# A change to a kernel

A Trainium2 kernel in raw Bass. Each change is traced through the code before it is run; then its result is given, and at the end why.

## The inputs

From the reference program:

~~~python
kernel_name = 'mk_lm_tower_d1_tok_ids256_r4_776bfb'
~~~

The reference program's inputs, by name, type and shape:

~~~text
x: int32 [2, 2048]
L0_tok_token_W: float32 [128, 64]
L0_tok_pe: float32 [128, 64]
L0_attn_ln1_g: float32 [64]
L0_attn_ln1_b: float32 [64]
L0_attn_qkv_w: float32 [64, 192]
L0_attn_qkv_b: float32 [192]
L0_attn_bias_table: float32 [1023]
L0_attn_scale: float32 []
L0_attn_proj_w: float32 [64, 64]
L0_attn_proj_b: float32 [64]
L0_attn_ln2_g: float32 [64]
L0_attn_ln2_b: float32 [64]
L0_ffn_Wg: float32 [64, 8]
L0_ffn_bg: float32 [8]
L0_ffn_bias: float32 [8]
L0_ffn_W1: float32 [8, 64, 128]
L0_ffn_b1: float32 [8, 128]
L0_ffn_W2: float32 [8, 128, 64]
L0_ffn_b2: float32 [8, 64]
~~~

## The kernel

This version passes the check below. Parts that the changes do not touch are left out, as marked.

~~~python
from contextlib import ExitStack
import concourse.bass as bass
from concourse import mybir
F32 = mybir.dt.float32
F16 = mybir.dt.float16
BF16 = mybir.dt.bfloat16
I32 = mybir.dt.int32
U32 = mybir.dt.uint32
ALU = mybir.AluOpType
ACT = mybir.ActivationFunctionType
AX = mybir.AxisListType
P = 128
VOCAB = 128
D = 64
SEQS, LEN = 2, 2048
ROWS = LEN // P
TABLE = 1023
FIRST = LEN // 2
SEP_ID, PAD_ID = 13, 1
# ... lines 20 to 25 stand in the diff
HSCALE = 32.0
YSCALE = HSCALE * XSCALE
TOE = 1408
TOE_FLAT = TOE - 1024
NQ = 4
HALF = NQ * P
JBLK = FIRST // P
FIRST_BLOCK = (0, 2, 6, 10, 14)
SIZE = (2, 4, 4, 4, 4)
# ... lines 35 to 41 stand in the diff
IDS = 257
W1W = EXPERTS * HID + EXPERTS
C_G2, C_B2, C_PB, C_GB, C_SC = 3 * D, 4 * D, 5 * D, 6 * D, 6 * D + 2 * EXPERTS
VECS = C_SC + 1
C_PROJ, C_G1, C_B1 = 3 * D, 4 * D, 4 * D + 1
QW = 4 * D + 2
def build(nc, x, token_w, vecs, qkv, bias_table, w1g, w2b1, b2, out):
    ids_dram = nc.dram_tensor("ids_scratch", (SEQS, LEN), BF16, kind="Internal").ap()
    with ExitStack() as ctx:
        def sb(name, shape, dt=F32):
            return ctx.enter_context(nc.sbuf_tensor(name, shape, dt))
        def sem(name):
            return ctx.enter_context(nc.semaphore(name))
        bank = [ctx.enter_context(nc.psum_tensor(f"bank{i}", [P, 512], F32)) for i in range(8)]
        iota_row = sb("iota_row", [P, P])
        iota_h = sb("iota_h", [P, P], F16)
        iota_p = sb("iota_p", [P, 1])
        ident = sb("ident", [P, P])
        ident_h = sb("ident_h", [P, P], F16)
# ... lines 61 to 66 stand in the diff
        is_sep = sb("is_sep", [ROWS, P])
# ... lines 68 to 86 stand in the diff
        qkv_sb = sb("qkv_sb", [D + 1, QW])
        gb_sum = sb("gb_sum", [P, EXPERTS])
# ... lines 89 to 95 left out
        b2_row = sb("b2_row", [1, EXPERTS * D])
        b2_rest = sb("b2_rest", [1, EXPERTS * D])
        b2_part = sb("b2_part", [1, 3, EXPERTS * D], BF16)
        b2_k = sb("b2_k", [3, EXPERTS * D], BF16)
# ... lines 100 to 102 left out
        vy = sb("vy", [P, 3, D])
        vstat = sb("vstat", [P, 3, 6])
        vmv = sb("vmv", [P, 3, 2])
        vvar = sb("vvar", [P, 3])
        vrs = sb("vrs", [P, 3])
        hvT = sb("hvT", [D + 1, IDS])
        qT = sb("qT", [D, IDS])
        kT = sb("kT", [D, IDS])
        vT = sb("vT", [D, IDS])
        vp = sb("vp", [P, 3, D + 1])
# ... lines 113 to 115 left out
        vh_skip = sb("vh_skip", [1, D + 1])
        v_sel = sb("v_sel", [8, 8, D + 1])
        cnt_late = sb("cnt_late", [P, SEQS])
# ... lines 119 to 127 stand in the diff
        eg = sb("eg", [P, GW])
        eg_hi = sb("eg_hi", [P, GW], F16)
# ... lines 130 to 133 left out
        sk_a = sb("sk_a", [P, 8])
        sk_p = sb("sk_p", [P, 8])
# ... lines 136 to 168 left out
        fin_part = sb("fin_part", [P, 3, 3, D], BF16)
        looked = sb("looked", [P, SEQS, 8, D])
# ... lines 171 to 177 stand in the diff
        s_ident = sem("s_ident")
        s_ids = sem("s_ids")
# ... lines 180 to 195 stand in the diff
        s_hl = sem("s_hl")
        s_hT = sem("s_hT")
        s_hTsb = sem("s_hTsb")
        s_qkv = sem("s_qkv")
        s_qsb = sem("s_qsb")
        s_ksb = sem("s_ksb")
        s_vproj = sem("s_vproj")
        s_vp = sem("s_vp")
# ... lines 204 to 212 left out
        s_b2p = sem("s_b2p")
        s_m = sem("s_m")
        s_a = sem("s_a")
        s_asb = sem("s_asb")
        s_p = sem("s_p")
        s_sk = sem("s_sk")
        s_skp = sem("s_skp")
# ... lines 220 to 232 left out
        s_lgread = sem("s_lgread")
# ... lines 234 to 275 left out
            def link(self, ins):
                self.n += 1
                ins.then_inc(self.s, 1)
                self.eng.wait_ge(self.s, self.n)
        block = ctx.enter_context(nc.Block())
# ... lines 281 to 294 stand in the diff
            sp.wait_ge(s_b2p, 1)
            sp.dma_start(b2_k[:], b2_part[:]).then_inc(loads["b2_k"], 16)
            stores = 0
            def store(dst, src):
                sp.dma_start(dst, src).then_inc(s_out, 16)
# ... lines 300 to 302 left out
            for u in range(1, UNITS):
                sp.wait_ge(s_fin, u + 1)
# ... lines 305 to 312 left out
                if u == 3:
                    for s in range(SEQS):
                        sp.wait_ge(s_looked, s + 1)
                        store(out[s, 0:FIRST, :].rearrange("(n p) d -> p n d", p=P), looked[:, s, :, :])
                    sp.wait_ge(s_looked, 3)
                    store(out[1, FIRST:FIRST + 1, :], looked1[:])
                    stores += 3
            sp.wait_ge(s_out, 16 * stores)
        @block.gpsimd
        def _(pool):
# ... lines 323 to 326 left out
            pool.iota(iota_p[:], [[0, 1]], base=0, channel_multiplier=1,
                      allow_small_or_imprecise_dtypes=True).then_inc(s_const, 1)
# ... lines 329 to 343 stand in the diff
                link(pool.tensor_copy(dst(1), left))
                link(pool.tensor_tensor(left, left, dst(1), ALU.subtract))
# ... lines 346 to 351 stand in the diff
                pool.wait_ge(loads["w2"], 16)
                pool.tensor_scalar(b1_col[:], w2_sb[:, EXPERTS * D:], HSCALE, 0.0, ALU.mult, ALU.add)
                pool.wait_ge(loads["w1"], 16)
                link(pool.tensor_scalar(w1_sb[:], w1_sb[:], XSCALE, 0.0, ALU.mult, ALU.add))
                link(pool.tensor_copy(w1_hi[:], w1_sb[:]))
                pool.tensor_tensor(w1_lo[:], w1_sb[:], w1_hi[:], ALU.subtract).then_inc(s_w1s, 1)
            def table_values():
                pool.wait_ge(s_vp, 2)
# ... lines 360 to 366 stand in the diff
                pool.wait_ge(loads["w2"], 16)
                w2 = w2_sb[:, 0:EXPERTS * D]
# ... lines 369 to 374 stand in the diff
            def rsqrt2(g):
                pool.wait_ge(s_var2, g + 1)
                pool.tensor_tensor(rs2[:, 0:SIZE[g]], var2[:, 0:SIZE[g]], neghalf[:, 0:SIZE[g]], ALU.pow).then_inc(s_rs2, 1)
            def fin_parts(step):
                src = fin_all[:, 0:3, :]
# ... lines 380 to 387 left out
                    link(pool.tensor_tensor(rest3, rest3, fin_part[:, 1], ALU.subtract))
                else:
# ... lines 390 to 396 stand in the diff
            rsqrt2(3); low(2, 5); low(2, 6); low(2, 7); fin_parts(0); fin_parts(1); fin_parts(2)
            fin_parts(3); rsqrt1(4); low(3, 0); low(3, 1); fin_parts(4); rsqrt2(4); low(3, 2); low(3, 3)
            low(3, 4); low(3, 5); low(3, 6); low(3, 7); low(4, 0); low(4, 1); low(4, 2); low(4, 4)
# ... lines 400 to 415 stand in the diff
                act.wait_ge(s_onet, s + 1)
                act.activation(oneh_junk[:, FIRST * s:FIRST * (s + 1) + s], oneh_t[:, LEN * s + FIRST:LEN * (s + 1) + s],
                               ACT.Copy, accum_out=cnt_late[:, s:s + 1]).then_inc(s_cntlate, 1)
            def read_v():
                act.wait_ge(s_qkv, 3)
                act.copy(vT[:], bank[5][0:D, 0:IDS]).then_inc(s_qsb, 1)
            def pair_exps():
                act.wait_ge(s_gmax, 1)
                for n, (a, b) in enumerate(((S0, S1), (S1, SK), (SK, GW))):
                    act.activation(eg[:, a:b], bank[6][:, a:b], ACT.Exp, bias=gmax[:, n:n + 1]).then_inc(s_eg, 1)
            def read_turned_exps():
                act.wait_ge(s_egT, 1)
                act.copy(egT[:, 0:2, :], bank[3][:, 0:2 * P].rearrange("p (s d) -> p s d", d=P))
                act.copy(egT[0:1, 2, :], bank[3][0:1, 2 * P:3 * P]).then_inc(s_egTsb, 1)
            def squares(g):
                act.wait_ge(s_u, g + 1)
                if g >= 1:
                    act.wait_ge(s_var1, g)
                act.activation(usq[:, 0:SIZE[g], :], bank[3][:, 0:SIZE[g] * (D + 1)].rearrange("p (b d) -> p b d", d=D + 1),
                               ACT.Square).then_inc(s_usq, 1)
            def score_tile(t):
                act.wait_ge(s_a, t + 1)
                if t >= 2:
                    act.wait_ge(s_p, t - 1)
                act.copy(a_sb[:, t % 2, :], bank[A_BANK[t]][:, :]).then_inc(s_asb, 1)
            def read_turned(g):
                act.wait_ge(s_xT, g + 1)
                if g >= 2:
                    act.wait_ge(s_z, EXPERTS * (g - 1))
                act.copy(xT[:, g % 2, 0:P * SIZE[g]], bank5h[:, 0:P * SIZE[g]]).then_inc(s_xTsb, 1)
            def hidden(k, e):
# ... lines 447 to 460 left out
            def choice_exp(g):
                act.wait_ge(s_gd, g + 1)
                act.activation(ge[:, 0:SIZE[g]], gd[:, 0:SIZE[g]], ACT.Exp).then_inc(s_ge, 1)
            def read_look(n):
                act.wait_ge(s_look, n + 1)
                if n < 2:
# ... lines 467 to 475 stand in the diff
            hidden(2, 2); score_tile(3); hidden(2, 3); hidden(2, 4); hidden(2, 5); hidden(2, 6)
            hidden(2, 7); read_turned(3); squares(4); hidden(3, 0); hidden(3, 1); hidden(3, 2)
# ... lines 478 to 482 left out
        def _(dve):
# ... lines 484 to 486 left out
            dve.wait_ge(s_const, 1)
            dve.tensor_scalar(ident_b[:], iota_row[:], iota_p[:, 0:1], None, ALU.is_equal)
            dve.tensor_copy(iota_h[:], iota_row[:])
            dve.tensor_scalar(pmask[:], iota_p[:], 1.0, None, ALU.min).then_inc(s_ident, 1)
            dve.tensor_scalar(ident[:], iota_row[:], iota_p[:, 0:1], None, ALU.is_equal)
            dve.tensor_scalar(ident_h[:], iota_row[:], iota_p[:, 0:1], None, ALU.is_equal).then_inc(s_ident, 1)
            dve.wait_ge(loads["ids"], 16)
            link(dve.tensor_copy(ids_f[:], ids_i[:]))
            dve.tensor_scalar(is_sep[:], ids_f[:, 0, :], float(SEP_ID), float(SKIP_ID - PAD_ID), ALU.is_equal, ALU.mult)
            link(dve.tensor_scalar(is_pad[:], ids_f[:, 1, :], float(PAD_ID), None, ALU.is_equal))
# ... lines 497 to 505 stand in the diff
            def row_stats(src, stats, means, var, n, mul, add, signal):
# ... lines 507 to 512 left out
                dve.tensor_scalar(var[:], means[:, :, 1], mul, add, ALU.mult, ALU.add).then_inc(signal, 1)
            def centre(dst, src, means, n):
# ... lines 515 to 562 stand in the diff
            def read_counts():
                dve.wait_ge(s_cnt, 1)
# ... lines 565 to 590 stand in the diff
                    ins = dve.tensor_reduce(gmax[:, n:n + 1], bank[6][:, a:b], AX.X, ALU.max)
                link(ins)
# ... lines 593 to 599 stand in the diff
                link(dve.tensor_reduce(vsum[:], vp[:, :, 0:D], AX.X, ALU.add))
                link(dve.tensor_scalar(vmean[:], vsum[:], 1.0 / D, None, ALU.mult))
                dve.tensor_tensor(vp[:, :, 0:D], vp[:, :, 0:D], vmean[:].unsqueeze(2).to_broadcast([P, 3, D]),
                                  ALU.subtract).then_inc(s_vp, 1)
            def split_exps():
# ... lines 605 to 618 stand in the diff
                dve.wait_ge(s_asb, t + 1)
                dve.scalar_tensor_tensor(pT[:, t, :], bank[M_BANK[t]][:, :], flat_w[:, s, half:half + 1],
                                         a_sb[:, t % 2, :], ALU.add, ALU.mult).then_inc(s_p, 1)
# ... lines 622 to 626 left out
            def rows_a(g):
                m = SIZE[g]
                dve.wait_ge(s_usq, g + 1)
                dve.tensor_scalar(deps[:, 0:m], usq[:, 0:m, D], EPS, None, ALU.mult)
                link(dve.tensor_reduce(uss[:, 0:m], usq[:, 0:m, 0:D], AX.X, ALU.add))
                dve.scalar_tensor_tensor(var1[:, 0:m], uss[:, 0:m], 1.0 / D, deps[:, 0:m], ALU.mult, ALU.add).then_inc(s_var1, 1)
            def rows_b(g):
                m, u, h, hg = parts_of(g)
                dve.wait_ge(s_rs1, g + 1)
                link(rescale(on[:, 0:m], u[:, :, 0:D], rs1[:, 0:m], m))
                link(dve.tensor_tensor(og[:, 0:m], on[:, 0:m], bcast(vec[:, C_G2:C_G2 + D], [P, m, D], 1), ALU.mult))
                dve.tensor_tensor(hg, og[:, 0:m], h, ALU.add).then_inc(s_h2, 1)
            def rows_b2(g):
                m, u, h, hg = parts_of(g)
                dve.wait_ge(s_h2, g + 1)
                row_stats(hg, stat, mv[:, 0:m], var2[:, 0:m], m, 1.0 / (XSCALE * XSCALE), EPS / (XSCALE * XSCALE), s_var2)
                link(centre(xc[:, 0:m], hg, mv[:, 0:m], m))
# ... lines 644 to 666 left out
            def choose_b(g):
# ... lines 668 to 678 left out
            def weigh(n):
                u, i = unit_of(n)
                dve.wait_ge(s_y, n + 1)
                dve.tensor_tensor(prod[:, n % 2], bank[Y_BANK[n % 2]][:, :].rearrange("p (e d) -> p e d", d=D),
                                  comb[:, u % 2, i, :].unsqueeze(2).to_broadcast([P, EXPERTS, D]),
                                  ALU.mult).then_inc(s_prod, 1)
            def gather(n):
# ... lines 686 to 688 left out
                if i == SIZE[u] - 1:
                    bs = slice(FIRST_BLOCK[u], n + 1)
# ... lines 691 to 702 stand in the diff
            def low(k, e):
                n = EXPERTS * k + e
                dve.wait_ge(s_hid, n + 1)
                if k >= 2:
# ... lines 707 to 717 stand in the diff
            rows_b(4); rows_b2(4); weigh(7); gather(7); rows_c(4); weigh(8); gather(8); weigh(9)
# ... lines 719 to 722 left out
        def _(pe_):
            mm = pe_.matmul
            pe_.wait_ge(s_ident, 1)
            pe_.wait_ge(s_ids, 1)
            for s in range(SEQS):
# ... lines 728 to 767 stand in the diff
                                 start=(j == 0 and part == 0), stop=(j == js - 1 and part == 1))
                if j1 >= js:
                    ins.then_inc(s_m, 1)
            def scores(t):
                s, half = tile_s(t)
                if t == 0:
                    pe_.wait_ge(s_egs, 1)
                    pe_.wait_ge(s_skrow, 1)
# ... lines 776 to 782 stand in the diff
                ins = mm(dst, eg_lo[:, P * s:P * s + P], oneh_t[:, q0:q0 + HALF], start=False, stop=(s == 0))
                if s:
# ... lines 785 to 800 stand in the diff
                for i in range(2 * NQ):
# ... lines 802 to 809 left out
            def skip_turn():
                pe_.wait_ge(s_skp, 1)
                pe_.transpose(bank[1][0:8, 0:P], sk_p[:], ident[:]).then_inc(s_skT, 1)
# ... lines 813 to 826 left out
            def attended(b, i):
# ... lines 828 to 839 left out
                if s:
# ... lines 841 to 852 stand in the diff
                for s in range(SEQS):
                    pe_.transpose(bank[3][:, P * s:P * s + P], eg[:, P * s:P * s + P], ident[:])
                pe_.transpose(bank[3][0:1, 2 * P:3 * P], eg[:, SK - 1:SK], ident[:]).then_inc(s_egT, 1)
            def embed(g):
# ... lines 857 to 863 stand in the diff
                    embedded(FIRST_BLOCK[g] + i, i)
            def attend(b, n):
# ... lines 866 to 870 left out
                if i + n == SIZE[g]:
# ... lines 872 to 883 stand in the diff
                ins.then_inc(s_xT, 1)
            def gate(g):
# ... lines 886 to 891 left out
            def first_layer(k, e):
# ... lines 893 to 898 left out
                if n < 2:
                    pe_.wait_ge(*((s_idcol, 1), (s_skTsb, 1))[n])
# ... lines 901 to 905 left out
            def second_layer(n):
# ... lines 907 to 938 left out
            def look_up(n):
# ... lines 940 to 945 stand in the diff
                    for i in range(FIRST // P):
                        ins = look(bank[5][:, D * i:D * i + D], n, LEN * n + P * i, P, P * i)
# ... lines 948 to 960 stand in the diff
            first_layer(2, 2); second_layer(2); second_layer(3); first_layer(2, 3); first_layer(2, 4)
# ... lines 962 to 970 left out
def kernel(**inputs):
# ... lines 972 to 976 left out
    table = a["attn_bias_table"]
    w1 = a["ffn_W1"].transpose(1, 0, 2).reshape(D, -1)
    w1 = _np.concatenate([w1, a["ffn_Wg"]], 1)
# ... lines 980 to 1003 left out
~~~

## The check

Each version is built for the chip and then run in the instruction-level simulator with its race detector on. The run must end, and the outputs must be finite and agree with the reference within bounds. A version can fail by a data race, a semaphore race, a deadlock, NaN or inf, wrong values, a read of memory that it has not written, or a refusal by the build. The simulator fills memory that was never written with NaN and refuses most reads of bytes that still belong to an earlier tile.

## Change 1, to the kernel above

~~~diff
--- before.py
+++ after.py
@@ -20,6 +20,7 @@
 SKIP_ID = 128
 EXPERTS, HID = 8, 128
 EPS = 1e-5
+LN_ESCALE = 15 * 0.6931471805599453
 ABSENT = -1e30
 ESCALE = 32768.0
 XSCALE = 64.0
@@ -35,7 +36,6 @@
 UNITS = len(SIZE)
 BLOCKS = sum(SIZE)
 MAXB = max(SIZE)
-BY_POOL = 3
 HSLOTS = 6
 S0, S1, SK = 0, 128, 257
 GW = 386
@@ -61,6 +61,7 @@
         ident_b = sb("ident_b", [P, P], BF16)
         ones_h = sb("ones_h", [P, 1], F16)
         ones_b = sb("ones_b", [P, P], BF16)
+        ones_f = sb("ones_f", [1, P])
         neghalf = sb("neghalf", [P, 8])
         ids_i = sb("ids_i", [ROWS, SEQS, P], I32)
         ids_f = sb("ids_f", [ROWS, SEQS, P])
@@ -68,19 +69,22 @@
         is_pad = sb("is_pad", [ROWS, P])
         ids_b = sb("ids_b", [ROWS, SEQS, P], BF16)
         id_col = sb("id_col", [P, SEQS * ROWS])
+        id_colh = sb("id_colh", [P, SEQS * ROWS], F16)
         oneh_j = sb("oneh_j", [P, SEQS * JBLK, P], F16)
         skip_j = sb("skip_j", [P, ROWS], F16)
         ids_all = sb("ids_all", [P, SEQS * LEN + 1], BF16)
         oneh_t = sb("oneh_t", [P, SEQS * LEN + 1], F16)
         oneh_junk = sb("oneh_junk", [P, LEN + 1], F16)
         skip_row = sb("skip_row", [1, LEN + 1], F16)
-        table_all = sb("table_all", [P, TABLE])
+        table_part = sb("table_part", [P, 8])
         hankel = sb("hankel", [P, 1024])
-        tmax = sb("tmax", [P, 2])
+        efull = sb("efull", [P, 1024])
+        tmax = sb("tmax", [P, 1])
+        ntop = sb("ntop", [1, 1])
         nbmax = sb("nbmax", [P, 1])
         toe_hi = sb("toe_hi", [P, TOE], F16)
         toe_lo = sb("toe_lo", [P, TOE], F16)
-        flat = sb("flat", [P, 1])
+        flat = efull[:, 0:1]
         w_tok = sb("w_tok", [P, D])
         vec = sb("vec", [P, VECS])
         hv = vec[:, 0:3 * D].rearrange("p (s d) -> p s d", d=D)
@@ -119,9 +123,10 @@
         cnt = sb("cnt", [P, SEQS, 2])
         cnt_half = sb("cnt_half", [P, SEQS, 3])
         skc = sb("skc", [P, ROWS])
-        sk_half = sb("sk_half", [P, 3])
+        sk_suf = sb("sk_suf", [P, ROWS])
         flat_w = sb("flat_w", [P, SEQS, 2])
-        sk_flat = sb("sk_flat", [P, 2])
+        sk_flat = sb("sk_flat", [P, JBLK])
+        sk_w = sb("sk_w", [P, JBLK])
         absent = sb("absent", [P, 3])
         absent_d = sb("absent_d", [P, IDS], BF16)
         gmax = sb("gmax", [P, 3])
@@ -171,7 +176,8 @@
         looked1 = sb("looked1", [1, D])
         rest = sb("rest", [P, 3 * D])
         loads = {n: sem("ld_" + n) for n in (
-            "ids", "table", "hankel", "scratch", "ids_all", "w_tok", "vecs", "qkv", "w1", "w2", "b2", "b2_k")}
+            "ids", "table", "hankel", "scratch", "ids_late", "ids_early", "w_tok", "hv", "vecs", "qkv", "w1", "w2",
+            "b2", "b2_k")}
         s_const = sem("s_const")
         s_dve = sem("s_dve")
         s_pool = sem("s_pool")
@@ -180,16 +186,20 @@
         s_idT = sem("s_idT")
         s_idcol = sem("s_idcol")
         s_onej = sem("s_onej")
-        s_onejp = sem("s_onejp")
         s_cnt = sem("s_cnt")
         s_cntread = sem("s_cntread")
         s_cntlate = sem("s_cntlate")
         s_absent = sem("s_absent")
         s_onet = sem("s_onet")
         s_skrow = sem("s_skrow")
+        s_tmax = sem("s_tmax")
+        s_tmaxT = sem("s_tmaxT")
+        s_ntop = sem("s_ntop")
+        s_ntops = sem("s_ntops")
         s_nbmax = sem("s_nbmax")
         s_expb = sem("s_expb")
         s_toe = sem("s_toe")
+        s_flat = sem("s_flat")
         s_hv = sem("s_hv")
         s_vvar = sem("s_vvar")
         s_vrs = sem("s_vrs")
@@ -281,14 +291,14 @@
         @block.sync
         def _(sp):
             sp.dma_start(ids_i[:], x.rearrange("s (r p) -> r s p", p=P)).then_inc(loads["ids"], 16)
-            sp.dma_start(vec[:], vecs.partition_broadcast(P)).then_inc(loads["vecs"], 16)
-            sp.dma_start(table_all[:], bias_table[0:TABLE].partition_broadcast(P)).then_inc(loads["table"], 16)
+            sp.dma_start(table_part[:], bias_table[0:1024].rearrange("(p c) -> p c", c=8)).then_inc(loads["table"], 16)
+            sp.dma_start(hankel[:], bass.AP(bias_table.tensor, 0, [[1, P], [1, 1024]])).then_inc(loads["hankel"], 16)
             sp.wait_ge(s_ids, 1)
             sp.dma_start(ids_dram.rearrange("s (r p) -> r s p", p=P), ids_b[:]).then_inc(loads["scratch"], 16)
-            sp.dma_start(hankel[:], bass.AP(bias_table.tensor, 0, [[1, P], [1, 1024]])).then_inc(loads["hankel"], 16)
             sp.wait_ge(loads["scratch"], 16)
-            sp.dma_start(ids_all[:, 0:SEQS * LEN],
-                         ids_dram.rearrange("s n -> (s n)").partition_broadcast(P)).then_inc(loads["ids_all"], 16)
+            ids_by_seq = ids_all[:, 0:SEQS * LEN].rearrange("p (s n) -> p s n", n=LEN)
+            sp.dma_start(ids_by_seq[:, :, FIRST:], ids_dram[:, FIRST:].partition_broadcast(P)).then_inc(loads["ids_late"], 16)
+            sp.dma_start(ids_by_seq[:, :, 0:FIRST], ids_dram[:, 0:FIRST].partition_broadcast(P)).then_inc(loads["ids_early"], 16)
             sp.dma_start(w1_sb[:], w1g).then_inc(loads["w1"], 16)
             sp.dma_start(b2_row[:], b2).then_inc(loads["b2"], 16)
             sp.dma_start(w2_sb[:], w2b1).then_inc(loads["w2"], 16)
@@ -329,15 +339,15 @@
             pool.memset(neghalf[:], -0.5)
             pool.memset(vp[:], 1.0)
             pool.memset(ones_h[:], 1.0)
+            pool.memset(ones_f[:], 1.0)
             pool.memset(ones_b[:], 1.0).then_inc(s_const, 1)
             pool.wait_ge(s_const, 2)
-            for n in range(2):
-                pool.wait_ge(s_vvar, n + 1)
-                pool.tensor_tensor(vrs[:], vvar[:], neghalf[:, 0:3], ALU.pow).then_inc(s_vrs, 1)
-            pool.wait_ge(s_idcol, 1)
-            pool.wait_ge(s_ident, 1)
-            for c in range(BY_POOL):
-                pool.tensor_scalar(oneh_j[:, c, :], iota_h[:], id_col[:, c:c + 1], 0.0, ALU.is_equal, ALU.add).then_inc(s_onejp, 1)
+            pool.wait_ge(s_vvar, 1)
+            pool.tensor_tensor(vrs[:], vvar[:], neghalf[:, 0:3], ALU.pow).then_inc(s_vrs, 1)
+            pool.wait_ge(s_expb, 1)
+            pool.tensor_copy(toe_hi[:, 0:TOE_FLAT], toe_hi[:, TOE_FLAT:TOE_FLAT + 1].to_broadcast([P, TOE_FLAT]))
+            pool.wait_ge(s_toe, 1)
+            pool.tensor_copy(toe_lo[:, 0:TOE_FLAT], toe_lo[:, TOE_FLAT:TOE_FLAT + 1].to_broadcast([P, TOE_FLAT])).then_inc(s_flat, 1)
             def parts(src, dst, left):
                 link(pool.tensor_copy(dst(0), src))
                 link(pool.tensor_tensor(left, src, dst(0), ALU.subtract))
@@ -346,6 +356,7 @@
                 return pool.tensor_copy(dst(2), left)
             rest3 = rest[:].rearrange("p (s d) -> p s d", d=D)
             pool.wait_ge(s_hv, 1)
+            pool.wait_ge(loads["vecs"], 16)
             link(pool.tensor_tensor(hb[:], hv, bcast(vec[:, C_B2:C_B2 + D], [P, 3, D], 1), ALU.add))
             parts(hb[:], lambda i: h_part[:, i], rest3).then_inc(s_hb, 1)
             def w1_parts():
@@ -360,7 +371,7 @@
                 pool.wait_ge(s_absent, 1)
                 for s in range(SEQS):
                     pool.tensor_scalar(vh[:, s, :], vp[:, s, :], cnt_half[:, s, 2:3], 0.0, ALU.mult, ALU.add)
-                link(pool.tensor_scalar(vh_skip[:], vp[0:1, 2, :], sk_half[0:1, 2:3], 0.0, ALU.mult, ALU.add))
+                link(pool.tensor_scalar(vh_skip[:], vp[0:1, 2, :], sk_suf[0:1, 0:1], 0.0, ALU.mult, ALU.add))
                 pool.tensor_tensor(v_sel[:], ident[0:8, 0:8].unsqueeze(2).to_broadcast([8, 8, D + 1]),
                                    bcast(vp[0:8, 2, :], [8, 8, D + 1], 1), ALU.mult).then_inc(s_vh, 1)
             def w2_parts():
@@ -369,6 +380,14 @@
                 link(pool.tensor_scalar(w2, w2, XSCALE, 0.0, ALU.mult, ALU.add))
                 link(pool.tensor_copy(w2_hi[:], w2))
                 pool.tensor_tensor(w2_lo[:], w2, w2_hi[:], ALU.subtract).then_inc(s_w2s, 1)
+            def bias_parts():
+                pool.wait_ge(loads["b2"], 16)
+                link(pool.tensor_scalar(b2_row[:], b2_row[:], YSCALE, 0.0, ALU.mult, ALU.add))
+                link(pool.tensor_copy(b2_part[:, 0], b2_row[:]))
+                link(pool.tensor_tensor(b2_rest[:], b2_row[:], b2_part[:, 0], ALU.subtract))
+                link(pool.tensor_copy(b2_part[:, 1], b2_rest[:]))
+                link(pool.tensor_tensor(b2_rest[:], b2_rest[:], b2_part[:, 1], ALU.subtract))
+                pool.tensor_copy(b2_part[:, 2], b2_rest[:]).then_inc(s_b2p, 1)
             def rsqrt1(g):
                 pool.wait_ge(s_var1, g + 1)
                 pool.tensor_tensor(rs1[:, 0:SIZE[g]], var1[:, 0:SIZE[g]], neghalf[:, 0:SIZE[g]], ALU.pow).then_inc(s_rs1, 1)
@@ -390,7 +409,7 @@
                     pool.tensor_copy(fin_part[:, 2], rest3).then_inc(s_fpart, 1)
             def low(k, e):
                 low_part(pool, k, e).then_inc(s_lo_p, 1)
-            w1_parts(); table_values(); rsqrt1(0); rsqrt2(0); w2_parts(); rsqrt1(1); low(0, 0)
+            w1_parts(); table_values(); bias_parts(); rsqrt1(0); rsqrt2(0); w2_parts(); rsqrt1(1); low(0, 0)
             low(0, 1); low(0, 2); rsqrt2(1); low(0, 3); low(0, 4); low(0, 5); rsqrt1(2); low(0, 6)
             low(0, 7); low(1, 0); low(1, 1); rsqrt2(2); low(1, 2); low(1, 3); low(1, 4); low(1, 5)
             rsqrt1(3); low(1, 6); low(1, 7); low(2, 0); low(2, 1); low(2, 2); low(2, 3); low(2, 4)
@@ -400,16 +419,24 @@
             low(4, 6); low(4, 7)
         @block.scalar
         def _(act):
+            act.dma_start(vec[:, 0:3 * D], vecs[0:3 * D].partition_broadcast(P)).then_inc(loads["hv"], 16)
             act.dma_start(w_tok[:], token_w).then_inc(loads["w_tok"], 16)
             act.dma_start(qkv_sb[:], qkv).then_inc(loads["qkv"], 16)
+            act.dma_start(vec[:, 3 * D:], vecs[3 * D:].partition_broadcast(P)).then_inc(loads["vecs"], 16)
             act.preload_act_table(ACT.Exp)
+            def table_exps(part):
+                cols = slice(HALF * part, HALF * (part + 1))
+                src = hankel[:, HALF * (1 - part):HALF * (2 - part)][:, ::-1]
+                act.activation(toe_hi[:, TOE_FLAT + HALF * part:TOE_FLAT + HALF * (part + 1)], src, ACT.Exp, bias=nbmax[:, 0:1])
+                act.activation(efull[:, cols], src, ACT.Exp, bias=nbmax[:, 0:1]).then_inc(s_expb, 1)
+            act.wait_ge(loads["hankel"], 16)
+            act.wait_ge(s_nbmax, 1)
+            table_exps(0)
             act.wait_ge(s_hT, 1)
             act.wait_ge(loads["qkv"], 16)
             act.activation(hvT[0:D, :], bank[2][0:D, 0:IDS], ACT.Identity, bias=qkv_sb[0:D, C_B1:C_B1 + 1],
                            scale=qkv_sb[0:D, C_G1:C_G1 + 1]).then_inc(s_hTsb, 1)
-            act.wait_ge(loads["hankel"], 16)
-            act.wait_ge(s_nbmax, 1)
-            act.activation(hankel[:], hankel[:], ACT.Exp, bias=nbmax[:, 0:1]).then_inc(s_expb, 1)
+            table_exps(1)
             act.wait_ge(s_qkv, 1)
             act.copy(qT[:], bank[3][0:D, 0:IDS]).then_inc(s_qsb, 1)
             def count_late(s):
@@ -467,9 +494,9 @@
                     act.copy(looked[:, n, :, :], bank[5][:, :].rearrange("p (n d) -> p n d", d=D)).then_inc(s_looked, 1)
                 else:
                     act.copy(looked1[:], bank[5][0:1, 0:D]).then_inc(s_looked, 1)
-            count_late(0); count_late(1); read_v(); pair_exps(); read_turned_exps(); squares(0)
-            score_tile(0); read_turned(0); choice_exp(0); squares(1); hidden(0, 0); hidden(0, 1)
-            hidden(0, 2); hidden(0, 3); score_tile(1); hidden(0, 4); hidden(0, 5); squares(2)
+            read_v(); count_late(0); count_late(1); pair_exps(); read_turned_exps(); squares(0)
+            score_tile(0); score_tile(1); read_turned(0); choice_exp(0); squares(1); hidden(0, 0); hidden(0, 1)
+            hidden(0, 2); hidden(0, 3); hidden(0, 4); hidden(0, 5); squares(2)
             read_turned(1); hidden(0, 6); hidden(0, 7); choice_exp(1); score_tile(2); hidden(1, 0)
             hidden(1, 1); hidden(1, 2); hidden(1, 3); hidden(1, 4); hidden(1, 5); squares(3)
             read_turned(2); hidden(1, 6); hidden(1, 7); hidden(2, 0); hidden(2, 1); choice_exp(2)
@@ -497,9 +524,11 @@
             link(dve.tensor_tensor(is_pad[:], is_pad[:], is_sep[:], ALU.mult))
             dve.tensor_copy(ids_b[:, 0, :], ids_f[:, 0, :])
             dve.tensor_tensor(ids_b[:, 1, :], ids_f[:, 1, :], is_pad[:], ALU.add).then_inc(s_ids, 1)
+            dve.wait_ge(loads["table"], 16)
+            dve.tensor_reduce(tmax[:], table_part[:], AX.X, ALU.max).then_inc(s_tmax, 1)
             dve.wait_ge(s_ident, 1)
             dve.wait_ge(loads["w_tok"], 16)
-            dve.wait_ge(loads["vecs"], 16)
+            dve.wait_ge(loads["hv"], 16)
             dve.scalar_tensor_tensor(hv[:, 0, :], w_tok[:], pmask[:, 0:1], hv[:, 0, :], ALU.mult, ALU.add)
             dve.scalar_tensor_tensor(hv[:, 1, :], w_tok[:], pmask[:, 0:1], hv[:, 1, :], ALU.mult, ALU.add).then_inc(s_hv, 1)
             dve.wait_ge(s_hv, 1)
@@ -515,48 +544,53 @@
                 return dve.tensor_tensor(dst, src, means[:, :, 0].unsqueeze(2).to_broadcast([P, n, D]), ALU.subtract)
             def rescale(dst, src, rs, n):
                 return dve.tensor_tensor(dst, src, rs[:].unsqueeze(2).to_broadcast([P, n, D]), ALU.mult)
-            row_stats(hv, vstat, vmv, vvar, 3, 1.0, EPS, s_vvar)
-            link(centre(vy[:], hv, vmv, 3))
+            for i in range(3):
+                ins = dve.bn_stats(vstat[:, i, :], hv[:, i, :])
+            dve.wait_ge(s_tmaxT, 1)
+            dve.tensor_reduce(ntop[:], bank[1][0:1, 0:P], AX.X, ALU.max, negate=True).then_inc(s_ntop, 1)
+            link(ins)
+            for i in range(3):
+                ins = dve.bn_aggr(vmv[:, i, :], vstat[:, i, :])
+            link(ins)
+            dve.tensor_scalar(vvar[:], vmv[:, :, 1], 1.0 + EPS, EPS * EPS, ALU.mult, ALU.add).then_inc(s_vvar, 1)
+            dve.wait_ge(s_ntops, 1)
+            dve.tensor_scalar(nbmax[:], bank[1][:, P:P + 1], LN_ESCALE, None, ALU.add).then_inc(s_nbmax, 1)
             dve.wait_ge(s_idT, 1)
             dve.tensor_copy(id_col[:], bank[0].bitcast(BF16)[:, 0:2 * ROWS]).then_inc(s_idcol, 1)
             dve.wait_ge(s_idcol, 1)
-            dve.wait_ge(loads["table"], 16)
-            dve.tensor_reduce(tmax[:, 0:1], table_all[:, 0:512], AX.X, ALU.max)
-            dve.wait_ge(s_vrs, 1)
-            link(rescale(vy[:], vy[:], vrs, 3))
-            row_stats(vy, vstat, vmv, vvar, 3, 1.0, EPS, s_vvar)
-            link(centre(vy[:], vy[:], vmv, 3))
-            link(dve.tensor_reduce(tmax[:, 1:2], table_all[:, 512:TABLE], AX.X, ALU.max))
-            dve.wait_ge(s_vrs, 2)
-            rescale(vy[:], vy[:], vrs, 3).then_inc(s_hl, 1)
-            link(dve.tensor_reduce(nbmax[:], tmax[:], AX.X, ALU.max))
-            dve.tensor_scalar(nbmax[:], nbmax[:], -1.0, None, ALU.mult).then_inc(s_nbmax, 1)
-            dve.tensor_scalar(skip_j[:], id_col[:, ROWS:2 * ROWS], float(SKIP_ID), None, ALU.is_equal)
-            def one_hot_rows():
-                for c in range(BY_POOL, SEQS * JBLK):
+            def one_hot_rows(c0, c1):
+                for c in range(c0, c1):
                     col = c // JBLK * ROWS + c % JBLK
                     ins = dve.tensor_scalar(oneh_j[:, c, :], iota_h[:], id_col[:, col:col + 1], None, ALU.is_equal)
                 ins.then_inc(s_onej, 1)
+            def spread_values():
+                dve.wait_ge(s_vrs, 1)
+                for i in range(3):
+                    ins = dve.tensor_scalar(vy[:, i, :], hv[:, i, :], vmv[:, i, 0:1], vrs[:, i:i + 1], ALU.subtract, ALU.mult)
+                ins.then_inc(s_hl, 1)
+            def skip_blocks():
+                dve.tensor_scalar(skip_j[:], id_col[:, ROWS:2 * ROWS], float(SKIP_ID), None, ALU.is_equal).then_inc(s_onej, 1)
             def one_hot_cols(a, b):
                 return dve.tensor_scalar(oneh_t[:, a:b], ids_all[:, a:b], iota_p[:, 0:1], None, ALU.is_equal)
             def late_one_hots():
-                dve.wait_ge(loads["ids_all"], 16)
+                dve.wait_ge(loads["ids_late"], 16)
                 link(dve.tensor_copy(ids_all[:, SEQS * LEN:], ids_all[:, LEN + FIRST:LEN + FIRST + 1]))
                 link(dve.memset(ids_all[:, LEN + FIRST:LEN + FIRST + 1], float(SKIP_ID)))
                 for s in range(SEQS):
                     one_hot_cols(LEN * s + FIRST, LEN * (s + 1) + s).then_inc(s_onet, 1)
             def early_one_hots():
+                dve.wait_ge(loads["ids_early"], 16)
                 for s in range(SEQS):
                     one_hot_cols(LEN * s, LEN * s + FIRST)
+                dve.tensor_scalar(skip_row[:, 0:FIRST], ids_all[0:1, LEN:LEN + FIRST], float(SKIP_ID), None,
+                                  ALU.is_equal).then_inc(s_skrow, 1)
+                dve.wait_ge(loads["vecs"], 16)
                 link(dve.tensor_tensor(gb_sum[:], vec[:, C_GB:C_GB + EXPERTS], vec[:, C_GB + EXPERTS:C_SC], ALU.add))
-            def toeplitz():
-                dve.wait_ge(s_expb, 1)
-                link(dve.tensor_scalar(toe_hi[:, TOE_FLAT:TOE], hankel[:, ::-1], ESCALE, None, ALU.mult))
-                link(dve.scalar_tensor_tensor(toe_lo[:, TOE_FLAT:TOE], hankel[:, ::-1], ESCALE, toe_hi[:, TOE_FLAT:TOE],
-                                              ALU.mult, ALU.subtract))
-            def toeplitz_flat():
-                dve.tensor_copy(toe_hi[:, 0:TOE_FLAT], toe_hi[:, TOE_FLAT:TOE_FLAT + 1].to_broadcast([P, TOE_FLAT]))
-                dve.tensor_copy(toe_lo[:, 0:TOE_FLAT], toe_lo[:, TOE_FLAT:TOE_FLAT + 1].to_broadcast([P, TOE_FLAT])).then_inc(s_toe, 1)
+            def toeplitz_low(part):
+                cols = slice(TOE_FLAT + HALF * part, TOE_FLAT + HALF * (part + 1))
+                dve.wait_ge(s_expb, part + 1)
+                dve.tensor_tensor(toe_lo[:, cols], efull[:, HALF * part:HALF * (part + 1)], toe_hi[:, cols],
+                                  ALU.subtract).then_inc(s_toe, 1)
             def read_k():
                 dve.wait_ge(s_qkv, 2)
                 dve.tensor_copy(kT[:], bank[4][0:D, 0:IDS]).then_inc(s_ksb, 1)
@@ -565,26 +599,24 @@
                 dve.tensor_copy(cnt[:].rearrange("p s c -> p (s c)"), bank[1][:, 0:4])
                 dve.tensor_copy(skc[:], bank[1][:, 8:8 + ROWS]).then_inc(s_cntread, 1)
                 dve.wait_ge(s_cntread, 1)
-                dve.tensor_reduce(sk_half[:, 0:1], skc[:, NQ:ROWS], AX.X, ALU.add)
-                dve.tensor_reduce(sk_half[:, 1:2], skc[:, 2 * NQ:ROWS], AX.X, ALU.add)
-                dve.tensor_reduce(sk_half[:, 2:3], skc[:], AX.X, ALU.add)
+                link(dve.tensor_tensor_scan(sk_suf[:, ::-1], skc[:, ::-1], skc[:, ::-1], 0.0, ALU.add, ALU.bypass))
+                dve.tensor_scalar(sk_flat[:], sk_suf[:, 1:1 + JBLK], flat, None, ALU.mult)
             def penalties():
                 dve.wait_ge(s_cntlate, SEQS)
                 dve.tensor_copy(cnt_half[:, :, 1], cnt_late[:])
                 link(dve.tensor_tensor(cnt_half[:, :, 0], cnt[:, :, 1], cnt_late[:], ALU.add))
                 link(dve.tensor_tensor(cnt_half[:, :, 2], cnt[:, :, 0], cnt_half[:, :, 0], ALU.add))
                 dve.tensor_scalar(absent[:, 0:2], cnt_half[:, :, 2], 0.0, ABSENT, ALU.is_equal, ALU.mult)
-                link(dve.tensor_scalar(absent[:, 2:3], sk_half[:, 2:3], 0.0, ABSENT, ALU.is_equal, ALU.mult))
+                link(dve.tensor_scalar(absent[:, 2:3], sk_suf[:, 0:1], 0.0, ABSENT, ALU.is_equal, ALU.mult))
                 dve.tensor_scalar(absent_d[:, 0:P], ident[:], absent[:, 0:1], None, ALU.mult)
                 dve.tensor_scalar(absent_d[:, P:2 * P], ident[:], absent[:, 1:2], None, ALU.mult)
                 dve.tensor_scalar(absent_d[:, 2 * P:2 * P + 1], ident[:, 0:1], absent[:, 2:3], None, ALU.mult).then_inc(s_absent, 1)
             def skip_columns():
-                dve.tensor_scalar(skip_row[:], ids_all[0:1, LEN:], float(SKIP_ID), None, ALU.is_equal).then_inc(s_skrow, 1)
+                dve.tensor_scalar(skip_row[:, FIRST:], ids_all[0:1, LEN + FIRST:], float(SKIP_ID), None,
+                                  ALU.is_equal).then_inc(s_skrow, 1)
             def flat_weights():
                 dve.wait_ge(s_toe, 1)
-                link(dve.tensor_tensor(flat[:], toe_hi[:, 0:1], toe_lo[:, 0:1], ALU.add))
-                dve.tensor_scalar(flat_w[:], cnt_half[:, :, 0:2], flat[:, 0:1], None, ALU.mult)
-                dve.tensor_scalar(sk_flat[:], sk_half[:, 0:2], flat[:, 0:1], None, ALU.mult)
+                dve.tensor_scalar(flat_w[:], cnt_half[:, :, 0:2], flat, None, ALU.mult)
             def row_maxima():
                 dve.wait_ge(s_g, 1)
                 for n, (a, b) in enumerate(((S0, S1), (S1, SK), (SK, GW))):
@@ -593,7 +625,8 @@
                 dve.tensor_scalar(gmax[:], gmax[:], -1.0, None, ALU.mult).then_inc(s_gmax, 1)
             def values():
                 dve.wait_ge(s_vproj, 1)
-                dve.scalar_tensor_tensor(vp[:, :, 0:D], bank[2][:, 0:3 * D].rearrange("p (s d) -> p s d", d=D),
+                dve.wait_ge(loads["vecs"], 16)
+                dve.scalar_tensor_tensor(vp[:, :, 0:D], bank[4][:, 0:3 * D].rearrange("p (s d) -> p s d", d=D),
                                          vec[:, C_SC:C_SC + 1], bcast(vec[:, C_PB:C_PB + D], [P, 3, D], 1),
                                          ALU.mult, ALU.add).then_inc(s_vp, 1)
                 dve.wait_ge(s_vp, 1)
@@ -605,14 +638,6 @@
                 dve.wait_ge(s_eg, 3)
                 link(dve.tensor_scalar(eg_hi[:], eg[:], ESCALE, None, ALU.mult))
                 dve.scalar_tensor_tensor(eg_lo[:], eg[:], ESCALE, eg_hi[:], ALU.mult, ALU.subtract).then_inc(s_egs, 1)
-            def bias_parts():
-                dve.wait_ge(loads["b2"], 16)
-                link(dve.tensor_scalar(b2_row[:], b2_row[:], YSCALE, None, ALU.mult))
-                link(dve.tensor_copy(b2_part[:, 0], b2_row[:]))
-                link(dve.tensor_tensor(b2_rest[:], b2_row[:], b2_part[:, 0], ALU.subtract))
-                link(dve.tensor_copy(b2_part[:, 1], b2_rest[:]))
-                link(dve.tensor_tensor(b2_rest[:], b2_rest[:], b2_part[:, 1], ALU.subtract))
-                dve.tensor_copy(b2_part[:, 2], b2_rest[:]).then_inc(s_b2p, 1)
             def key_part(t):
                 s, half = tile_s(t)
                 dve.wait_ge(s_m, t + 1)
@@ -691,12 +716,9 @@
                     dve.tensor_tensor(fin_all[:, bs, :], acc[:, 0:SIZE[u]], h_all[:, bs, :], ALU.add).then_inc(s_fin, 1)
             def skip_key():
                 dve.wait_ge(s_sk, 1)
-                link(dve.tensor_copy(sk_a[:], bank[1][:, 8:16]))
-                for half in range(2):
-                    q = slice(NQ * half, NQ * half + NQ)
-                    ins = dve.scalar_tensor_tensor(sk_p[:, q], bank[1][:, q], sk_flat[:, half:half + 1], sk_a[:, q],
-                                                   ALU.add, ALU.mult)
-                ins.then_inc(s_skp, 1)
+                dve.tensor_copy(sk_a[:], bank[1][:, 8:16])
+                link(dve.tensor_tensor(sk_w[:], bank[1][:, 0:JBLK], sk_flat[:], ALU.add))
+                dve.tensor_tensor(sk_p[:], sk_w[:], sk_a[:], ALU.mult).then_inc(s_skp, 1)
             def skip_key_rows():
                 dve.wait_ge(s_skT, 1)
                 dve.tensor_copy(sk_pT[:], bank[1][0:8, 0:P]).then_inc(s_skTsb, 1)
@@ -707,11 +729,12 @@
                     dve.wait_ge(s_y, FIRST_BLOCK[k - 1])
                 link(dve.tensor_copy(hid_hi[:, k % 2, e, 0:P * SIZE[k]], hid[:, n % HSLOTS, 0:P * SIZE[k]]))
                 low_part(dve, k, e).then_inc(s_lo_d, 1)
-            one_hot_rows(); late_one_hots(); toeplitz(); toeplitz_flat(); read_k(); read_counts()
-            penalties(); early_one_hots(); values(); flat_weights(); row_maxima(); skip_columns()
-            bias_parts(); split_exps(); rows_a(0); rows_b(0); rows_b2(0); skip_key(); rows_c(0)
-            key_part(0); skip_key_rows(); choose_a(0); choose_b(0); rows_a(1); rows_b(1); rows_b2(1)
-            key_part(1); rows_c(1); rows_a(2); choose_a(1); rows_b(2); rows_b2(2); weigh(0); key_part(2)
+            one_hot_rows(JBLK, JBLK + NQ); spread_values(); one_hot_rows(JBLK + NQ, 2 * JBLK); toeplitz_low(0)
+            one_hot_rows(0, JBLK); skip_blocks(); toeplitz_low(1); read_k(); late_one_hots(); read_counts()
+            values(); skip_columns(); penalties(); flat_weights(); row_maxima(); early_one_hots()
+            split_exps(); rows_a(0); rows_b(0); rows_b2(0); skip_key(); rows_c(0)
+            key_part(0); skip_key_rows(); key_part(1); choose_a(0); choose_b(0); rows_a(1); rows_b(1); rows_b2(1)
+            rows_c(1); rows_a(2); choose_a(1); rows_b(2); rows_b2(2); weigh(0); key_part(2)
             gather(0); rows_c(2); weigh(1); choose_b(1); rows_a(3); choose_a(2); gather(1); rows_b(3)
             rows_b2(3); weigh(2); gather(2); weigh(3); choose_b(2); gather(3); weigh(4); key_part(3)
             gather(4); weigh(5); rows_c(3); gather(5); rows_a(4); choose_a(3); weigh(6); gather(6)
@@ -728,40 +751,52 @@
                 ins = pe_.transpose(bank[0].bitcast(BF16)[:, ROWS * s:ROWS * s + ROWS], ids_b[:, s, :],
                                     ident_b[0:ROWS, 0:ROWS])
             ins.then_inc(s_idT, 1)
+            pe_.wait_ge(s_ident, 2)
+            pe_.wait_ge(s_tmax, 1)
+            pe_.transpose(bank[1][0:1, 0:P], tmax[:], ident[:]).then_inc(s_tmaxT, 1)
+            pe_.wait_ge(s_const, 2)
+            pe_.wait_ge(s_ntop, 1)
+            mm(bank[1][:, P:P + 1], ones_f[:], ntop[:], start=True, stop=True).then_inc(s_ntops, 1)
             pe_.wait_ge(s_hl, 1)
-            pe_.wait_ge(s_ident, 2)
             for i in range(2):
                 pe_.transpose(bank[2][0:D, P * i:P * i + P], vy[:, i, :], ident[:])
             pe_.transpose(bank[2][0:D, 2 * P:IDS], vy[0:1, 2, :], ident[0:1, 0:1]).then_inc(s_hT, 1)
             pe_.wait_ge(s_hTsb, 1)
             for i in range(3):
                 mm(bank[3 + i][0:D, 0:IDS], qkv_sb[:, D * i:D * i + D], hvT[:], start=True, stop=True).then_inc(s_qkv, 1)
-            pe_.wait_ge(s_onej, 1)
-            pe_.wait_ge(s_onejp, BY_POOL)
-            pe_.wait_ge(s_const, 2)
-            for s in range(SEQS):
-                for c in range(2):
-                    for j in range(NQ):
-                        mm(bank[1][:, 2 * s + c:2 * s + c + 1], oneh_j[:, JBLK * s + NQ * c + j, :], ones_h[:],
-                           start=(j == 0), stop=(j == NQ - 1))
-            mm(bank[1][:, 8:8 + ROWS], ones_b[:], skip_j[:], start=True, stop=True).then_inc(s_cnt, 1)
+            def counts():
+                pe_.wait_ge(s_onej, 4)
+                pe_.wait_ge(s_nbmax, 1)
+                for s in range(SEQS):
+                    for c in range(2):
+                        for j in range(NQ):
+                            mm(bank[1][:, 2 * s + c:2 * s + c + 1], oneh_j[:, JBLK * s + NQ * c + j, :], ones_h[:],
+                               start=(j == 0), stop=(j == NQ - 1))
+                mm(bank[1][:, 8:8 + ROWS], ones_b[:], skip_j[:], start=True, stop=True).then_inc(s_cnt, 1)
             def of_slot(x, i):
                 return x[:, P * i:P * i + P] if i < 2 else x[:, 2 * P:IDS].to_broadcast([D, P])
             def project_values():
                 pe_.wait_ge(s_qsb, 2)
+                pe_.wait_ge(s_ksb, 1)
                 for i in range(3):
-                    ins = mm(bank[2][:, D * i:D * i + D], of_slot(vT, i), qkv_sb[0:D, C_PROJ:C_PROJ + D], start=True, stop=True)
+                    ins = mm(bank[4][:, D * i:D * i + D], of_slot(vT, i), qkv_sb[0:D, C_PROJ:C_PROJ + D], start=True, stop=True)
                 ins.then_inc(s_vproj, 1)
             def weights(t, j0=0, j1=2 * NQ):
                 s, half = tile_s(t)
                 if t == 0 and j0 == 0:
                     pe_.wait_ge(s_toe, 1)
+                    pe_.wait_ge(s_onej, 1)
                 if t == 1 and j0 == 0:
-                    pe_.wait_ge(s_vp, 1)
+                    pe_.wait_ge(s_toe, 2)
+                    pe_.wait_ge(s_onej, 2)
+                    pe_.wait_ge(s_hTsb, 1)
                 if t >= 2 and j0 == 0:
+                    pe_.wait_ge(s_onej, 3)
                     pe_.wait_ge(s_p, t)
                 js = (NQ, 2 * NQ)[half]
                 for j in range(j0, min(j1, js)):
+                    if t == 0 and j == 1:
+                        pe_.wait_ge(s_flat, 1)
                     z = TOE_FLAT + HALF * half - P * j
                     for part, toe in enumerate((toe_hi, toe_lo)):
                         ins = mm(bank[M_BANK[t]][:, :], oneh_j[:, JBLK * s + j, :], toe[:, z:z + HALF],
@@ -776,7 +811,8 @@
                     pe_.wait_ge(s_qsb, 2)
                 if t >= 1:
                     pe_.wait_ge(s_asb, t)
-                    pe_.wait_ge(s_lgread, t)
+                if t >= 2:
+                    pe_.wait_ge(s_lgread, (0, 0, 1, 3)[t])
                 q0 = LEN * s + FIRST + HALF * half
                 dst = bank[A_BANK[t]][:, :]
                 mm(dst, eg_hi[:, P * s:P * s + P], oneh_t[:, q0:q0 + HALF], start=True, stop=False)
@@ -785,16 +821,14 @@
                     for part, e in enumerate((eg_hi, eg_lo)):
                         ins = mm(dst, e[0:1, SK:SK + P], skip_row[:, q0 - LEN:q0 - LEN + HALF], start=False, stop=part == 1)
                 ins.then_inc(s_a, 1)
-            def skip_weights(i0, i1):
-                pe_.wait_ge(s_toe, 1)
+            def skip_weights():
+                pe_.wait_ge(s_toe, 2)
                 pe_.wait_ge(s_cntread, 1)
-                for i in range(i0, i1):
-                    js = NQ * (i // NQ + 1)
-                    for j in range(js):
-                        z = TOE_FLAT + P * (i - j)
-                        for part, toe in enumerate((toe_hi, toe_lo)):
-                            mm(bank[1][:, i:i + 1], toe[:, z:z + P], skip_j[:, j:j + 1],
-                               start=(j == 0 and part == 0), stop=(j == js - 1 and part == 1))
+                for d in range(JBLK):
+                    z = TOE_FLAT + P * d
+                    for part, toe in enumerate((toe_hi, toe_lo)):
+                        mm(bank[1][:, d:JBLK], toe[:, z:z + P], skip_j[:, 0:JBLK - d], start=(d == 0 and part == 0),
+                           stop=(d == JBLK - 1 and part == 1), skip_group_check=True)
             def skip_scores():
                 pe_.wait_ge(s_egs, 1)
                 pe_.wait_ge(s_skrow, 1)
@@ -841,12 +875,16 @@
                     pe_.wait_ge(s_skTsb, 1)
                     ins = mm(u, sk_pT[:], v_sel[:, r, :], start=False, stop=True)
                 return ins
+            pairs = ((S0, S1, 0), (S1, SK, P), (SK, GW, P))
             def pair_scores():
                 pe_.wait_ge(s_ksb, 1)
+                pe_.wait_ge(s_qsb, 1)
+                for i, (a, b, k0) in enumerate(pairs):
+                    mm(bank[6][:, a:b], of_slot(qT, i), kT[:, k0:k0 + b - a], start=(i == 0), stop=False, skip_group_check=True)
+            def pair_penalties():
                 pe_.wait_ge(s_absent, 1)
-                for i, (a, b, k0) in enumerate(((S0, S1, 0), (S1, SK, P), (SK, GW, P))):
-                    mm(bank[6][:, a:b], of_slot(qT, i), kT[:, k0:k0 + b - a], start=True, stop=False)
-                    ins = mm(bank[6][:, a:b], ones_b[:], absent_d[:, k0:k0 + b - a], start=False, stop=True)
+                for a, b, k0 in pairs:
+                    ins = mm(bank[6][:, a:b], ones_b[:], absent_d[:, k0:k0 + b - a], start=False, stop=True, skip_group_check=True)
                 ins.then_inc(s_g, 1)
             def turn_exps():
                 pe_.wait_ge(s_eg, 3)
@@ -857,7 +895,7 @@
                 if g == 0:
                     pe_.wait_ge(s_hb, 1)
                     pe_.wait_ge(s_skrow, 1)
-                    pe_.wait_ge(s_ksb, 1)
+                    pe_.wait_ge(s_vp, 1)
                 else:
                     pe_.wait_ge(s_h2, g)
                 for i in range(SIZE[g]):
@@ -872,12 +910,9 @@
                     ins.then_inc(s_u, 1)
             def turn(g):
                 pe_.wait_ge(s_xs, g + 1)
-                if g == 0:
-                    pe_.wait_ge(s_asb, 1)
-                else:
+                pe_.wait_ge(s_asb, (2, 3, 3, 4, 4)[g])
+                if g:
                     pe_.wait_ge(s_lgread, g)
-                    if g < NQ:
-                        pe_.wait_ge(s_asb, g + 1)
                 for b in range(SIZE[g]):
                     ins = pe_.transpose(bank5h[:, P * b:P * b + P], xs[:, g % 2, b, :, :].rearrange("p a d -> p (a d)"),
                                         ident_h[:])
@@ -940,6 +975,7 @@
                 if n == 0:
                     pe_.wait_ge(s_fpart, 1)
                     pe_.wait_ge(s_lgread, UNITS)
+                    pe_.wait_ge(s_skrow, 2)
                 else:
                     pe_.wait_ge(s_looked, n)
                 if n < 2:
@@ -948,13 +984,13 @@
                 else:
                     ins = look(bank[5][0:1, 0:D], 1, SEQS * LEN, 1, LEN)
                 ins.then_inc(s_look, 1)
-            project_values(); skip_weights(0, 4); pair_scores(); weights(0, 0, 4); turn_exps()
-            weights(1, 0, 2); embed(0); weights(1, 2, 4); attend(0, 2); skip_weights(4, 8)
-            skip_scores(); weights(1, 4, 6); scores(0); embed(1); skip_turn(); turn(0); gate(0)
-            attend(2, 4); first_layer(0, 0); first_layer(0, 1); scores(1); first_layer(0, 2)
-            first_layer(0, 3); weights(1, 6, 8); first_layer(0, 4); embed(2); first_layer(0, 5)
-            attend(6, 4); first_layer(0, 6); turn(1); weights(2, 0, 2); gate(1); first_layer(0, 7)
-            scores(2); first_layer(1, 0); first_layer(1, 1); second_layer(0); first_layer(1, 2)
+            weights(0, 0, 4); counts(); pair_scores(); project_values(); weights(1, 0, 4); skip_weights()
+            weights(1, 4, 8); pair_penalties(); embed(0); turn_exps(); attend(0, 2); skip_scores(); scores(0)
+            scores(1); embed(1); skip_turn(); attend(2, 4); turn(0); gate(0)
+            first_layer(0, 0); first_layer(0, 1); weights(2, 0, 2); embed(2); first_layer(0, 2)
+            attend(6, 4); first_layer(0, 3); first_layer(0, 4); first_layer(0, 5)
+            scores(2); first_layer(0, 6); turn(1); gate(1); first_layer(0, 7)
+            first_layer(1, 0); first_layer(1, 1); second_layer(0); first_layer(1, 2)
             weights(2, 2, 4); first_layer(1, 3); second_layer(1); first_layer(1, 4); first_layer(1, 5)
             embed(3); attend(10, 4); first_layer(1, 6); turn(2); first_layer(1, 7); gate(2)
             weights(3, 0, 2); first_layer(2, 0); scores(3); weights(3, 2, 4); first_layer(2, 1)
~~~

### Trace

**1. Hunks in order.**
- Constants: LN_ESCALE is added and BY_POOL removed.
- Buffers: ones_f, id_colh, table_part [P,8], efull [P,1024], ntop, sk_suf and sk_w are new. `flat` becomes `efull[:, 0:1]`.
- Semaphores: ids_late, ids_early, hv, s_tmax, s_tmaxT, s_ntop, s_ntops and s_flat come in. s_onejp goes.
- SP: the table load is reshaped, ids_all loads in two halves, and the vec load moves to ACT in two parts.
- Pool: one pow, the flat copies, bias_parts, and the sk_suf operand.
- ACT: table_exps writes toe_hi and efull in two parts. score_tile(1) moves before read_turned(0), and read_v moves first.
- DVE: a cross-partition maximum via PE bank 1, a merged double normalisation, four s_onej steps, toeplitz_low, a suffix scan, a new skip_key and a new order.
- PE: the maximum's transpose and broadcast, counts as a function, values in bank 4, skip_weights by diagonals, pair scores split from penalties, changed waits in scores and turn, and a new order.

**2. Table maximum.** DVE reduces table_part after `loads["table"]` and raises s_tmax. PE transposes into `bank[1][0:1, 0:P]` and raises s_tmaxT. DVE reduces with negate into ntop and raises s_ntop. PE multiplies ones_f [1,P] by ntop into column P and raises s_ntops. DVE then writes nbmax. Could counts collide in bank 1 with DVE's read of column P? `pe_.wait_ge(s_nbmax, 1)` in counts closes that. The pool memset of ones_f precedes the second s_const step, on which PE waits.

**3. Toeplitz pieces.** Part 0 takes hankel 512..1023 reversed into toe columns 384..895, and part 1 takes 0..511 into 896..1407. This is the old reversal. LN_ESCALE is ln 32768, so entries stay at or below about 32768, inside F16. weights(0), j=0, reads 384..895 after s_toe 1. At j=1 z is 256, and `pe_.wait_ge(s_flat, 1)` covers the flat columns. weights(1), j=0, reads 896..1407 after s_toe 2. These orders hold.

**4. Merged normalisation.** Two passes give 1/sqrt(v + eps(v + eps)) = 1/sqrt(v(1+eps) + eps²). That is the printed `1.0 + EPS, EPS * EPS`. The last bn_stats is linked after the ntop reduction, but before bn_aggr reads vstat. The values agree.

**5. Skip weights.** For column i, d runs 0..i and j = i-d, with z = 384+128d. The first matmul has start and writes all eight columns; d=7 writes column 7 only. Keys j > i fall in flat columns, and `sk_suf[:, 1:1 + JBLK]` gives sums from i+1. The sums match the old ones. The start flag clears bank 1's bits, but counts were copied out first, by `pe_.wait_ge(s_cntread, 1)`.

**6. Pair scores in bank 6.** The first matmul, columns 0..127 on 128 partitions, clears the whole bank's bits. The Trainium skill's PSUM page says a later matmul without the flag overwrites where the bit is clear, so columns 128..256 and 257..385 start fresh. Penalties then add. The printed calls between name banks 4 and 1 and M_BANK[1]; M_BANK's definition is left out.

**7. Split loads.** Late one-hots wait ids_late and use columns 1024..2047 and 3072..4096; the early DMA writes 0..1023 and 2048..3071, which are disjoint. look_up waits `s_skrow` 2, raised after the early one-hots. vec columns from 192 on are read after `loads["vecs"]` in Pool, in values() and before rows_b.

**8. Queues up to gate(0).**
- PE runs weights(0), counts, pair_scores, project_values, weights(1), skip_weights, the penalties, embed(0), turn_exps, attend(0,2), skip_scores, scores(0) and scores(1).
- scores(1) waits s_asb 1. ACT reaches score_tile(0) after squares(0), fed by attend(0,2).
- score_tile(1) raises s_asb to 2 before read_turned(0).
- turn(0) waits `(2, 3, 3, 4, 4)[0]` = 2, which is satisfied. read_turned(0) then gets s_xT 1.

No cycle appears here.

**9. Queues around turn(1).** Which ACT instruction brings s_asb to the value turn(1) needs? PE's order is attend(6,4), first_layer(0,3) to (0,5), scores(2), first_layer(0,6), turn(1), gate(1). turn(1) executes `pe_.wait_ge(s_asb, (2, 3, 3, 4, 4)[g])` with g=1, so it waits for 3.

s_asb is raised only by `act.copy(a_sb[:, t % 2, :], ...).then_inc(s_asb, 1)`, one per score_tile. The third raise is score_tile(2).

ACT's order is `squares(2)`, then `read_turned(1); hidden(0, 6); hidden(0, 7); choice_exp(1); score_tile(2)`. read_turned(1) executes `act.wait_ge(s_xT, g + 1)`, so it waits s_xT ≥ 2. s_xT is raised once per turn by `ins.then_inc(s_xT, 1)`, so the second raise is the end of turn(1).

Therefore PE stands at turn(1) with s_asb = 2, and ACT stands at read_turned(1) with s_xT = 1. score_tile(2) lies behind ACT's wait, and the transposes lie behind PE's. Each queue is in order, so neither moves.

**10. Can anything break it?** scores(2) has been issued ahead of turn(1) and its s_a count is 3, but ACT cannot get past its own wait to read it. In the old code, turn(1) waited `s_asb` g+1 = 2, and scores(2) came after it, so ACT's order was consistent. The new PE order moved scores(2) ahead of turn(1) and raised the wait to 3, while the ACT line with read_turned(1) before score_tile(2) is unchanged context. Lines of hidden are left out, but nothing printed gives another raise of s_asb.

**11. Later places.** turn(2) waits 3 and turn(3) waits 4, neither reached. scores(3) waits s_lgread 3 after gate(2), consistent in itself. DVE's key_part(1) waits s_asb 2, which is met before the stall.

**12. Weighing.** The early chain and the arithmetic close on printed lines; the bank reuse rests in part on left-out lines, the definitions of M_BANK and A_BANK among them. The cycle between PE's turn(1) and ACT's read_turned(1) does not depend on timing and is met on every schedule. The forecast is a hang: PE waits on s_asb 3 and ACT waits on s_xT 2.

Verdict before the run: it deadlocks (chance of passing: 4 in 100).

### Result

The version deadlocked.

~~~text
DeadlockException: Deadlock detected!
simulate(): machine quiescent with 30 timeline(s) still parked — deadlock:
  core 0 I-1367: parked on SemWait { wait: SyncWait { sync_type: semaphore, id: 159, ant_name: Some("s_asb"), wait_mode: sem_ge_imm, wait_value: Some(3), wait_reg: None }, receive_overhead_ns: 12 }
  core 0 I-166: parked on SemWait { wait: SyncWait { sync_type: semaphore, id: 180, ant_name: Some("s_hid"), wait_mode: sem_ge_imm, wait_value: Some(7), wait_reg: None }, receive_overhead_ns: 35 }
  core 0 I-338: parked on SemWait { wait: SyncWait { sync_type: semaphore, id: 173, ant_name: Some("s_xT"), wait_mode: sem_ge_imm, wait_value: Some(2), wait_reg: None }, receive_overhead_ns: 8 }
[cut]
~~~

## Trying a fix

Step 9 found this fault. I-1367, parked on s_asb for 3, is PE at turn(1); I-338, parked on s_xT for 2, is ACT at read_turned(1). The third s_asb must come before that wait, so score_tile(2) has to precede read_turned(1); turn(1) keeps its guard, likely for a shared bank.

~~~diff
--- before.py
+++ after.py
@@ -498,5 +498,5 @@
             score_tile(0); score_tile(1); read_turned(0); choice_exp(0); squares(1); hidden(0, 0); hidden(0, 1)
             hidden(0, 2); hidden(0, 3); hidden(0, 4); hidden(0, 5); squares(2)
-            read_turned(1); hidden(0, 6); hidden(0, 7); choice_exp(1); score_tile(2); hidden(1, 0)
+            score_tile(2); read_turned(1); hidden(0, 6); hidden(0, 7); choice_exp(1); hidden(1, 0)
             hidden(1, 1); hidden(1, 2); hidden(1, 3); hidden(1, 4); hidden(1, 5); squares(3)
             read_turned(2); hidden(1, 6); hidden(1, 7); hidden(2, 0); hidden(2, 1); choice_exp(2)
~~~

scores(2) stands before turn(1) on PE, so s_a reaches 3 without ACT's later work. score_tile(2) also needs s_p 1, which key_part(0) supplies. It then raises s_asb to 3, turn(1) runs, and read_turned(1) gets its count. No space or semaphore total changes. turn(2) and turn(3) agree with the printed orders. The risk is a bank or numerical fault in left-out lines that the stall hid; it seems smaller than the case for passing. Chance of passing: 86 in 100.

The patched version passed the check.

The pass confirms that the cycle is gone and that no second fault showed under the check; the patched version was not run on a chip. The patch cures the fault and gives up no part of the change: turn(1) already had to follow score_tile(2). Moving scores(2) back behind turn(1), with a wait for 2, would also break this cycle but take back part of the new PE order. The shared bank was a guess at left-out lines.

## Why change 1 failed

The deciding rule is in the code's own waits, with each engine running its stream in order: a wait can be met only if the call that raises its count is not queued behind something that needs the waiting instruction or one queued after it. Before the change, turn(1) waited for `g + 1` = 2 and scores(2) came after it. A chip executing these waits would hang too (not run): by the Trainium skill's overview, engines synchronize only through semaphores.

The trace in hindsight. The forecast of a hang was right. Step 9 decided it, by asking which ACT call supplies the count that PE's turn(1) needs, and the result bears it out. Step 10 correctly named the old protection. Step 6 rested on the left-out M_BANK and step 10 noted the unseen body of hidden; the result contradicts neither. The patched version passes the check with the early chain, the merged normalisation, the diagonal skip weights and the split loads unchanged, so in the simulator those closures stand.

To carry over. When a change reorders calls on an engine or raises a semaphore wait there, find in the other engine's order which call supplies that count, and check that no wait ahead of it needs, directly or through further engines, the instruction now waiting or one queued behind it.
